# A change to a kernel

A Trainium2 kernel in raw Bass. Each change is traced through the code before it is run; then its result is given, and at the end why.

## The inputs

The reference program's inputs, by name, type and shape:

~~~text
x: float32 [128, 64, 128]
ctx_1024: float32 [128, 64, 128]
mask_BxSxS2_bf1: bool [128, 64, 64]
g_xattn: float32 [4]
g_ffn: float32 [4]
L0_xattn_Wq: float32 [128, 1024]
L0_xattn_Wk: float32 [128, 1024]
L0_xattn_Wv: float32 [128, 1024]
L0_xattn_Wo: float32 [1024, 128]
L0_ffn_W_sw: float32 [128, 8]
L0_ffn_b_sw: float32 [8]
L0_ffn_W1: float32 [8, 128, 512]
L0_ffn_b1: float32 [8, 512]
L0_ffn_W2: float32 [8, 512, 128]
L0_ffn_b2: float32 [8, 128]
L1_xattn_wq: float32 [128, 128]
L1_xattn_bq: float32 [128]
L1_xattn_wk: float32 [128, 128]
L1_xattn_bk: float32 [128]
L1_xattn_wv: float32 [128, 128]
L1_xattn_bv: float32 [128]
L1_xattn_wo: float32 [128, 128]
L1_xattn_bo: float32 [128]
L1_ffn_w1: float32 [512, 128]
L1_ffn_b1: float32 [512]
L1_ffn_w2: float32 [128, 512]
L1_ffn_b2: float32 [128]
L2_xattn_Wq: float32 [128, 128]
L2_xattn_bq: float32 [128]
L2_xattn_Wk: float32 [128, 128]
L2_xattn_bk: float32 [128]
L2_xattn_Wv: float32 [128, 128]
L2_xattn_bv: float32 [128]
L2_xattn_Wo: float32 [128, 128]
L2_xattn_bo: float32 [128]
L2_ffn_router_kernel_DE: float32 [128, 8]
L2_ffn_kernel_gating_EDF: float32 [8, 128, 256]
L2_ffn_kernel_up_EDF: float32 [8, 128, 256]
L2_ffn_kernel_down_EFD: float32 [8, 256, 128]
L3_xattn_Wq: float32 [128, 128]
L3_xattn_bq: float32 [128]
L3_xattn_Wk: float32 [128, 128]
L3_xattn_bk: float32 [128]
L3_xattn_Wv: float32 [128, 128]
L3_xattn_bv: float32 [128]
L3_xattn_Wo: float32 [128, 128]
L3_xattn_bo: float32 [128]
L3_ffn_Wg: float32 [128, 8]
L3_ffn_W1: float32 [8, 128, 512]
L3_ffn_b1: float32 [8, 512]
L3_ffn_W2: float32 [8, 512, 128]
L3_ffn_b2: float32 [8, 128]
~~~

## The kernel

This version passes the check below. Parts that the changes do not touch are left out, as marked.

~~~python
from contextlib import ExitStack
import numpy as np
import concourse.bass as bass
from concourse import mybir
P = 128
ALU = mybir.AluOpType
ACT = mybir.ActivationFunctionType
F32 = mybir.dt.float32
BF16 = mybir.dt.bfloat16
U8 = mybir.dt.uint8
I32 = mybir.dt.int32
U32 = mybir.dt.uint32
# ... lines 13 to 15 left out
TILES = TOKENS // P
# ... lines 17 to 52 left out
class Step:
# ... lines 54 to 56 left out
    def live(self, s):
        return self.i is not None or 0 <= self.t - s < self.items
    def par(self, s, buffers=2):
        return (self.t - s) % buffers
    def item(self, s):
        return self.t - s if self.i is None else self.i * self.unroll + (self.t - s)
    def done(self, s):
        if self.i is None:
            return max(0, min(self.t - s + 1, self.items))
        if s not in self.counts:
            self.counts[s] = self.eng.to_reg(self.i * self.unroll + (self.t - s + 1))
        return self.counts[s]
    def count(self, s):
        if self.i is None:
            return max(0, self.t - s + 1)
        return self.eng.to_reg(self.i * self.unroll + (self.t - s + 1))
# ... lines 73 to 83 left out
def wait(eng, sem, count):
    if not (isinstance(count, int) and count <= 0):
        eng.wait_ge(sem, count)
# ... lines 87 to 143 left out
        g, par, n = self.g, t.par(s), t.done(s)
# ... lines 145 to 164 left out
        self.topv, self.scaled = ph.sb("weigh_topv", [P, T]), ph.sb("weigh_scaled", [P, T])
# ... lines 166 to 188 left out
        done = [0]
# ... lines 190 to 255 left out
class Router:
# ... lines 257 to 270 left out
        self.chosen, self.before, self.of_batch = ph.sb("chosen", wide, BF16), ph.sb("before", [P, EXPERTS], BF16), ph.sb("of_batch", [P, EXPERTS])
# ... lines 272 to 278 left out
        self.sent = [ph.sem(f"sent{k}") for k in range(2)]
# ... lines 280 to 303 left out
    def scatter(self, nc, pool, t, s):
        g, k = self.g, self.tiles
        out = s + 4 + self.nb
        sent_before = t.landed(out + 2, k * self.ks)
        slotted = t.batches(out - self.nb + 1 + (t.t - out) % self.nb, self.nb) if t.live(out) else None
        if t.live(out):
            if self.slots_clear and t.t == out:
# ... lines 311 to 319 stand in the diff
    def add_eps(self, nc, pool, t, s):
# ... lines 321 to 328 left out
    def finish(self, pool, items):
        for k in range(2):
            pool.wait_ge(self.sent[k], 16 * self.tiles * self.ks * items // 2)
    def count(self, nc, pe, t, s, bank):
        tri, ones = self.g.const_bf[:, C_TRI:C_TRI + P], self.g.const_bf[:, C_ONES:C_ONES + P]
        chosen = self.chosen[:, :, :].rearrange("p t e -> p (t e)")
        n = BATCH_TILES * EXPERTS
        nc.tensor.matmul(bank[:, 0:n], tri, chosen, start=True, stop=False)
        for shift in range(EXPERTS, n, EXPERTS):
            nc.tensor.matmul(bank[:, shift:n], ones, chosen[:, 0:n - shift], start=False, stop=False)
        return nc.tensor.matmul(bank[:, 0:n], ones, self.before[:, :].unsqueeze(1).broadcast_to([P, BATCH_TILES, EXPERTS]),
                         start=False, stop=True)
# ... lines 341 to 358 left out
    def dve(self, nc, dve, t, s, updated, n_updated, read, n_read):
# ... lines 360 to 363 left out
        slotted = t.batches(s + 4, self.nb) if batch4 else None
# ... lines 365 to 441 left out
def beats(t, first, n):
    return max(0, min(t - first + 1, n))
def attention_split(nc, g, name, gate_col, wq, bq, wk, bk, wv, bv, wo, bo, kind, mask=None, head=None, stream=None, router=None, weights=None, out=None):
    ITEMS = TILES // 2
    SCALE = float(1.0 / np.sqrt(np.float32(8)))
    HIDE = float(2.0 ** 100)
    folded, stable = kind == "masked", kind == "stable"
    STAT, NORM, TURN, PROJ = 1, 2, 3, 4
    SCORE, PROB, OUT, STREAM = (5, 6, 7, 8) if stable else (5, 7, 8, 9)
    SLOTS_QK, SLOTS_CTX = 4, 8
    LAST = STREAM + 1
    with ExitStack() as ctx:
        ph = Phase(nc, ctx, name)
        head = head and Head(ph, g, head)
        tail = router and Router(ph, g, *router, 2)
# ... lines 457 to 504 left out
        T0 = STREAM
        DEPTH = LAST + 5 if tail else LAST
        XV_BEATS, TURNED_FROM = ITEMS + PROB - TURN, T0 + 2 if folded else OUT
        TURNED_BEATS = (ITEMS + (T0 + 2 if tail else OUT)) - TURNED_FROM
        RANKS_BEATS = ITEMS + 1
        def turns(t):
            return (not folded and t.live(OUT)) or (tail and t.live(T0 + 2))
        def ranks(t):
            return tail and (t.live(T0 + 3) or tail.batch(t, T0 + 4))
# ... lines 514 to 595 left out
        def _(dve):
# ... lines 597 to 637 left out
            def statistics(t):
                if t.live(STAT):
# ... lines 640 to 648 left out
                        last = V.bn_aggr(mv[:, t.par(STAT), tile, :], st[:, t.par(STAT), tile, :])
# ... lines 650 to 656 stand in the diff
                last.then_inc(xn_done, 1)
            def step(t):
                n = t.done(SCORE)
                if t.live(SCORE) and not stable:
                    wait(dve, s_filled, n)
# ... lines 662 to 668 stand in the diff
                    wait(dve, rest_done, n)
                    V.tensor_copy(split[:, :, 1, :], rest[:, :, :]).then_inc(mid_done, 1)
                    wait(dve, mid_done, n)
                    V.tensor_tensor(split[:, :, 2, :], rest[:, :, :], split[:, :, 1, :], ALU.subtract).then_inc(split_done, 1)
# ... lines 673 to 679 stand in the diff
                if t.live(OUT):
                    o = Z[:, 2, 0:288].rearrange("p (h b c) -> p b h c", b=2, c=9)
# ... lines 682 to 696 stand in the diff
                    if t.live(T0 + 3):
# ... lines 698 to 711 stand in the diff
                if not folded:
                    statistics(t)
                if tail:
                    tail.dve(nc, dve, t, T0, wo_drained, t.done(T0), ranks_drained, beats(t.t, T0 + 3, RANKS_BEATS))
# ... lines 716 to 721 left out
        def _(act):
            if stable:
                nc.scalar.preload_act_table_set("natural_log_exp_and_others")
            def step(t):
# ... lines 726 to 740 stand in the diff
                        last.then_inc(q_ready, 1)
                        for j in range(4):
                            last = nc.scalar.activation(k_m[:, t.par(PROJ, SLOTS_QK), j, :], QK[:, 256:512], ACT.Identity,
                                                        bias=bk_masked[:, j:j + 1], scale=g.const[:, C_JMASK + j:C_JMASK + j + 1])
                    last.then_inc(qk_drained, 1)
# ... lines 746 to 749 left out
                if t.live(TURN) or t.live(PROB):
                    wait(act, xv_filled, beats(t.t, TURN, XV_BEATS))
# ... lines 752 to 776 left out
        def _(pe):
# ... lines 778 to 782 left out
            def scores_read(t):
                if not stable:
                    wait(pe, top_done, t.done(SCORE))
            def bank_read(t, r):
                if stable:
                    wait(pe, plus_done, 4 * t.done(PROB) - 3 + r)
# ... lines 789 to 804 stand in the diff
# ... lines 805 to 809 left out
                    for tile in range(2):
                        for b in range(2):
                            for r in range(4):
                                rows = slice(32 * r, 32 * r + 32)
                                seq = slice(128 * tile + 64 * b, 128 * tile + 64 * b + 64)
                                last = nc.tensor.matmul(Z[64 * b:64 * b + 64, r, 256 * tile:256 * tile + 256], k_t[rows, slot, seq],
                                                        q_m[rows, slot, :, seq], start=stable and tile == 0, stop=tile == 1 and not folded)
                    if not folded:
# ... lines 818 to 829 stand in the diff
# ... lines 830 to 833 left out
                        if folded and tile == 0:
                            last.then_inc(scored, 1)
# ... lines 836 to 842 stand in the diff
                                                    hide[:, 1, 2 * t.item(PROB) + tile, :].unsqueeze(1).broadcast_to([P, 4, 64]),
# ... lines 844 to 850 stand in the diff
                                                    hide[:, 0, 2 * t.item(SCORE) + tile, :].unsqueeze(1).broadcast_to([P, 4, 64]),
                                                    start=False, stop=tile == 1)
# ... lines 853 to 860 stand in the diff
                    nc.tensor.matmul(QK[:, 0:256], wq_s[:, :], xn_t[:, t.par(PROJ), :], start=True, stop=True).then_inc(qk_filled, 1)
                if stable:
# ... lines 863 to 869 stand in the diff
                            last = nc.tensor.transpose(XV[:, P * tile:P * tile + P], xn[:, t.par(TURN), tile, :], ident)
                    if t.live(PROB):
# ... lines 872 to 874 left out
                        for tile in range(2):
                            last = nc.tensor.matmul(XV[:, 256 + P * tile:256 + P * tile + P], ctx_t[:, t.par(PROB, SLOTS_CTX), P * tile:P * tile + P],
# ... lines 877 to 886 stand in the diff
                            col = 256 * tile + 64 * (h % 4)
                            last = nc.tensor.matmul(Z[64 * tile:64 * tile + 64, 2, 18 * h:18 * h + 18], term[:, t.par(OUT), h // 4, col:col + 64],
                                                    val[:, t.par(OUT), tile, h, :, :].rearrange("p b c -> p (b c)"), start=True, stop=True)
                    last.then_inc(o_filled, 1)
# ... lines 891 to 901 stand in the diff
                        wait(pe, tail.chosen_done, t.batches(T0 + 4, tail.nb))
                        last = tail.count(nc, pe, t, T0, RANKS[:, 64:128])
# ... lines 904 to 916 stand in the diff
                            last = nc.tensor.transpose(TURNED[:, P * b:P * b + P], ctx_out[:, t.par(OUT), b, :], ident)
                    if tail and t.live(T0 + 2):
                        last = tail.transpose(nc, pe, t, T0, TURNED[:, 256:512])
# ... lines 920 to 930 stand in the diff
# ... lines 931 to 941 left out
                    last.then_inc(wo_filled, 1)
# ... lines 943 to 947 left out
def attention_wide(nc, g, t_in, router, dropped, later):
    ITEMS, DEPTH = TILES, 8
    SCALE = 1.0 / 8.0
    with ExitStack() as ctx:
        ph = Phase(nc, ctx, "l0")
        tail = Router(ph, g, *router, 1)
# ... lines 954 to 965 left out
        S, O = ph.ps("S", [P, 2, 8, 64]), ph.ps("O", [P, 2, 8, 64])
# ... lines 967 to 974 left out
        tail.slots_clear = (filled_first, 16 * FILLS)
# ... lines 976 to 980 left out
        NAMES = "k0 k1 q0 q1 pt0 pt1 v0 v1".split()
        BANK = dict(k0=0, k1=1, q0=2, q1=3, pt0=0, pt1=1, v0=2, v1=0)
        MISC = R[:, 3, :]
        filled = {n: ph.sem(n + "_filled") for n in NAMES}
        drained = {n: ph.sem(n + "_drained") for n in NAMES}
# ... lines 986 to 1018 left out
        def _(pool):
            def step(t):
                n0, n5 = t.done(0), t.done(5)
# ... lines 1022 to 1040 left out
        def _(dve):
# ... lines 1042 to 1047 left out
            def step(t):
                n0, n1, n3, n4, n5, n6 = (t.done(s) for s in (0, 1, 3, 4, 5, 6))
                if t.live(3):
                    wait(dve, filled["k1"], n3)
                    nc.vector.tensor_copy(k_t[:, t.par(3), 4:8, :], R[:, BANK["k1"], :].rearrange("p (c n) -> p c n", c=4)).then_inc(
                        drained["k1"], 1)
                if t.live(5):
# ... lines 1055 to 1067 stand in the diff
                    wait(dve, o_filled, n6)
# ... lines 1069 to 1071 left out
                    last.then_inc(o1_drained, 1)
                if t.live(2) or t.live(7) or t.live(10) or t.live(11) or tail.batch(t, 12):
                    wait(dve, misc_filled, t.count(2))
# ... lines 1075 to 1085 left out
                    last.then_inc(misc_drained, 1)
                updated = min(t.count(2), ITEMS + 10)
                tail.dve(nc, dve, t, 8, misc_drained, updated, misc_drained, updated)
                if t.live(10):
                    wait(dve, tail.xn_done, t.done(10))
                    wait(dve, mix_stored[t.par(10)], t.landed(12))
                    nc.vector.scalar_tensor_tensor(mixed[:, t.par(10), :], g.xn[:, t.item(10), :], g.gate[:, 4:5], g.x[:, t.item(10), :],
# ... lines 1093 to 1099 stand in the diff
                if t.live(0):
# ... lines 1101 to 1106 left out
        def _(act):
            def step(t):
                n3, n4, n5, n6 = (t.done(s) for s in range(3, 7))
                def copy_out(name, count, out, scale=1.0):
                    wait(act, filled[name], count)
# ... lines 1112 to 1123 left out
                if t.live(6):
# ... lines 1125 to 1128 left out
                    last.then_inc(o0_drained, 1)
                if t.live(4):
                    flat = prob[:, t.par(4, 4), :, :, :].rearrange("p h a k -> p (h a k)")
                    wait(act, s_drained, n4)
# ... lines 1133 to 1136 left out
        def _(pe):
# ... lines 1138 to 1155 stand in the diff
                        last.then_inc(filled[name], 1)
                if t.live(6):
# ... lines 1158 to 1166 stand in the diff
                                                       prob[:, t.par(6, 4), 4 * c + k, :, :].rearrange("p a k -> p (a k)"), ident)
                        last.then_inc(filled[f"pt{c}"], 1)
                if t.live(5):
# ... lines 1170 to 1188 stand in the diff
                                rows = slice(64 * h, 64 * h + 64)
                                last = nc.tensor.matmul(S[64 * b:64 * b + 64, h, k, :], q_t[rows, t.par(4), k, 64 * b:64 * b + 64],
# ... lines 1191 to 1201 stand in the diff
                                rows, side = slice(64 * h, 64 * h + 64), 64 * (h ^ b)
                                last = nc.tensor.matmul(O[side:side + 64, h, k, :], val[rows, t.par(6), b, k, :],
# ... lines 1204 to 1211 stand in the diff
                    if t.live(10):
                        last = tail.transpose(nc, pe, t, 8, MISC[:, 2 * P:3 * P])
# ... lines 1214 to 1221 stand in the diff
                                                        out_t[:, t.par(7), k, b, :], wo_s[:, b, k, :], start=k == 0, stop=k == 7)
# ... lines 1223 to 1225 left out
                    last.then_inc(misc_filled, 1)
            pe.wait_ge(ready, 1)
            pipeline(pe, ITEMS, DEPTH + 5, step, UNROLL)
def experts(nc, g, name, slots, rows, w1, b1, w2, b2, kind, gate_col):
    dynamic, gated = kind == "silu", kind == "relu"
    ITEMS = TOP2_TILES if dynamic else SLOT_TILES
    DEPTH, XS = 5, 4
    FC = 2 if dynamic else 4
    C = ERF_C if kind == "gelu" else 1.0
    XN, TOKEN, FIRST, LOGITS = (c - (R_XN if dynamic else 0) for c in (R_XN, R_TOKEN, R_FIRST, R_LOGITS))
    with ExitStack() as ctx:
# ... lines 1237 to 1252 left out
        h_filled = [ph.sem(f"h_filled{c}") for c in range(4)]
        h_drained = [ph.sem(f"h_drained{c}") for c in range(4)]
        gate_ready = [ph.sem(f"gate_ready{c}") for c in range(2)]
# ... lines 1256 to 1264 left out
        def _(sp):
            def step(t):
                n3, n4 = t.done(3), t.done(4)
# ... lines 1268 to 1294 left out
                if t.live(2):
                    e = expert(2)
                    wait(sp, y_drained, n4)
# ... lines 1298 to 1303 left out
        def _(pool):
# ... lines 1305 to 1312 stand in the diff
            pool.wait_ge(go, 1)
# ... lines 1314 to 1317 left out
        def _(dve):
# ... lines 1319 to 1321 left out
            def step(t):
                n1, n2, n3 = t.done(1), t.done(2), t.done(3)
# ... lines 1324 to 1387 left out
        def _(act):
            def step(t):
                n2, n3 = t.done(2), t.done(3)
                if t.live(2):
# ... lines 1392 to 1394 left out
                    for c in range(FC):
# ... lines 1396 to 1399 left out
                        else:
                            wait(act, b1_ready, n2)
                            nc.scalar.activation(hid[:, t.par(2), c, :], H[:, c, :], ACT.Gelu if kind == "gelu" else ACT.Relu,
                                                 bias=b1_scaled[:, t.par(2), c:c + 1], scale=C).then_inc(h_drained[c], 1)
# ... lines 1404 to 1406 left out
        def _(pe):
            def step(t):
                n1, n2, n3, n4 = (t.done(s) for s in range(1, 5))
                w1_landed = t.landed(2, 1 if dynamic else 2)
                w2_landed = t.landed(3, 1 if dynamic else 2)
                if t.live(2):
                    for c in range(4):
# ... lines 1414 to 1431 stand in the diff
                        for c in range(FC):
                            last = nc.tensor.matmul(Y[:, P * k:P * k + P], hid[:, t.par(3), c, P * k:P * k + P],
                                                    w2_s[:, t.par(3), c, :], start=c == 0, stop=c == FC - 1)
                    last.then_inc(y_filled, 1)
            pe.wait_ge(go, 1)
            pipeline(pe, ITEMS, DEPTH, step)
def bitlinear_ffn(nc, g, t_in):
    ITEMS, DEPTH, RING = TILES // 2, 12, 8
    gate_col = 5
    with ExitStack() as ctx:
# ... lines 1442 to 1470 left out
        def roots(t):
            return max(0, min(t, ROOTS))
        def scales(t):
            return max(0, min(t - 2, SCALES))
# ... lines 1475 to 1482 left out
        def _(pool):
            G_ = nc.gpsimd
            def step(t):
# ... lines 1486 to 1488 left out
                wait(pool, rooted, roots(t.t - 1))
                G_.tensor_scalar(mean[:, 0:2], mv[:, t.par(1, RING), :, 1], LN_EPS, None, ALU.add).then_inc(means, 1)
                if t.t >= 3:
                    x_root = root[:, (t.t - 2) % RING, 0:2]
                    wait(pool, rooted, roots(t.t - 2))
                    G_.tensor_tensor(square[:, :], x_root, x_root, ALU.mult).then_inc(squared, 1)
                    wait(pool, h_ssq, t.done(8))
                    G_.tensor_scalar(mean[:, 4:6], ssq[:, t.par(8, 4), :], 1.0 / FF, LN_EPS, ALU.mult, ALU.add).then_inc(means, 1)
                    pool.wait_ge(squared, scales(t.t))
                    G_.tensor_tensor(square[:, :], square[:, :], mv[:, t.par(3, RING), :, 1], ALU.mult).then_inc(widened, 1)
# ... lines 1499 to 1506 stand in the diff
                    wait(pool, x_big, t.done(3))
                    wait(pool, h_big, t.done(8))
                    wait(pool, scaled, scales(t.t - 1))
                    G_.tensor_tensor(unit[:, :], big[:, t.t % 4, :], root[:, slot, 2:6], ALU.mult).then_inc(unit_part, 1)
                    pool.wait_ge(unit_part, scales(t.t))
                    G_.tensor_scalar(unit[:, :], unit[:, :], 1e-5, 1.0 / 127.0, ALU.max, ALU.mult).then_inc(unit_done, 1)
# ... lines 1513 to 1523 stand in the diff
                step(Step(pool, ITEMS, t))
        @block.vector
        def _(dve):
# ... lines 1527 to 1554 left out
            dve.wait_ge(ready, 1)
# ... lines 1556 to 1579 stand in the diff
                    wait(dve, stats_part, t.done(0))
                    for k in range(2):
                        last = V.bn_aggr(mv[:, t.par(0, RING), k, :], st[:, t.par(0), k, :])
# ... lines 1583 to 1603 stand in the diff
                    last.then_inc(h_read, 1)
                if t.live(11):
                    wait(dve, y_read, t.done(11))
                    xs = g.x[:, t.item(11) * 2:t.item(11) * 2 + 2, :]
                    V.tensor_tensor(xs, xs, term[:, :, :], ALU.add).then_inc(y_added, 1)
# ... lines 1609 to 1611 left out
        def _(act):
            act.wait_ge(ready, 1)
            def step(t):
                if t.live(4):
                    wait(act, scaled, scales(t.t - 1))
                    wait(act, xt_filled, t.done(6))
                    for k in range(2):
                        last = nc.scalar.activation(x_round[:, t.par(4), k, :], xn[:, t.par(4, 4), k, :], ACT.Identity, bias=magic[:, :],
                                                    scale=mult[:, (t.t - 1) % RING, k:k + 1])
# ... lines 1621 to 1644 stand in the diff
                    last.then_inc(h_ssq, 1)
# ... lines 1646 to 1648 left out
        def _(pe):
# ... lines 1650 to 1653 left out
            def step(t):
                if t.live(6):
                    wait(pe, xt_drained, t.done(6))
                    wait(pe, h_read, t.done(7))
                    for k in range(2):
                        last = nc.tensor.matmul(H[:, k, :], xq_t[:, t.par(6), k, :], w_q[0][:, :], start=True, stop=True)
# ... lines 1660 to 1666 stand in the diff
                if t.live(10):
                    wait(pe, h_rounded, t.done(10))
                    wait(pe, ht_drained, t.done(11))
                    for k in range(8):
# ... lines 1671 to 1678 stand in the diff
                    last.then_inc(y_filled, 1)
# ... lines 1680 to 1764 left out
~~~

## The check

Each version is built for the chip and then run in the instruction-level simulator with its race detector on. The run must end, and the outputs must be finite and agree with the reference within bounds. A version can fail by a data race, a semaphore race, a deadlock, NaN or inf, wrong values, a read of memory that it has not written, or a refusal by the build. The simulator fills memory that was never written with NaN and refuses most reads of bytes that still belong to an earlier tile.

## Change 1, to the kernel above

~~~diff
--- before.py
+++ after.py
@@ -311,9 +311,9 @@
                 pool.wait_ge(*self.slots_clear)
             for tile in range(t.item(out) * k, t.item(out) * k + k):
                 for c in range(self.ks):
-                    wait(pool, self.put_done, slotted)
-                    wait(pool, self.xn_done, t.done(out))
-                    wait(pool, self.sent[t.par(out)], sent_before)
+                    if c == 0 and tile % k == 0:
+                        wait(pool, self.put_done, slotted)
+                        wait(pool, self.sent[t.par(out)], sent_before)
                     pool.indirect_dma_start(
                         self.slots, bass.IndirectOffsetOnAxis(ap=g.put[c][:, tile:tile + 1], axis=0), g.row[:, tile, self.sent_cols], None,
                         bounds_check=self.slots.shape[0] - 1, oob_is_err=False).then_inc(self.sent[t.par(out)], 16)
@@ -650,7 +650,8 @@
                     last.then_inc(stats_done, 1)
             def normalise(t):
                 wait(dve, rstd_done, t.done(NORM))
-                wait(dve, xv_filled, beats(t.t - 1, TURN, XV_BEATS))
+                if not t.live(OUT if stable else SCORE):
+                    wait(dve, xv_filled, beats(t.t - 1, TURN, XV_BEATS))
                 for tile in range(2):
                     last = V.tensor_scalar(xn[:, t.par(NORM), tile, :], g.x[:, t.item(NORM) * 2 + tile, :],
                                            mv[:, t.par(NORM), tile, 0:1], rstd[:, t.par(NORM), tile:tile + 1], ALU.subtract, ALU.mult)
@@ -662,7 +663,6 @@
                     V.tensor_reduce(top[:, :, :].rearrange("p r a -> p (r a)"), X[:, :, :].rearrange("p r (a k) -> p (r a) k", k=64),
                                     AX.X, ALU.max).then_inc(top_done, 1)
                     wait(dve, top_done, n)
-                    wait(dve, top_filled, t.done(SCORE + 1))
                     V.tensor_copy(split[:, :, 0, :], top[:, :, :]).then_inc(hi_done, 1)
                     wait(dve, hi_done, n)
                     V.tensor_tensor(rest[:, :, :], top[:, :, :], split[:, :, 0, :], ALU.subtract).then_inc(rest_done, 1)
@@ -673,7 +673,6 @@
                 if t.live(PROB) and stable:
                     for r in range(4):
                         wait(dve, relu_done, 4 * t.done(PROB) - 3 + r)
-                        wait(dve, o_filled, t.done(PROB + 2))
                         V.tensor_scalar(prob_t[:, t.par(PROB), r, :], Z[:, r, :], 0.0, None, ALU.max).then_inc(plus_done, 1)
                 if folded:
                     statistics(t)
@@ -682,15 +681,12 @@
                     wait(dve, o_filled, t.done(OUT))
                     V.reciprocal(recip[:, :, :], o[:, :, :, 8]).then_inc(recip_done, 1)
                     wait(dve, recip_done, t.done(OUT))
-                    if folded:
-                        wait(dve, wo_filled, t.done(OUT + 2))
-                    else:
-                        wait(dve, turned_filled, beats(t.t - 2, TURNED_FROM, TURNED_BEATS))
                     V.tensor_tensor(ctx_out[:, t.par(OUT), :, :].rearrange("p b (h c) -> p b h c", c=8), o[:, :, :, 0:8],
                                     recip[:, :, :].unsqueeze(3).broadcast_to([P, 2, 16, 8]), ALU.mult).then_inc(o_drained, 1)
                 if ranks(t):
-                    wait(dve, ranks_filled, beats(t.t, T0 + 3, RANKS_BEATS))
-                    if not stable:
+                    if stable or not t.live(SCORE):
+                        wait(dve, ranks_filled, beats(t.t, T0 + 3, RANKS_BEATS))
+                    else:
                         wait(dve, top_filled, n)
                     if tail.batch(t, T0 + 4):
                         last = tail.read_counts(nc, RANKS[:, 64:128])
@@ -698,14 +694,14 @@
                         last = tail.read_scores(nc, t, T0, RANKS[:, 0:16])
                     last.then_inc(ranks_drained, 1)
                 if t.live(SCORE) and not stable:
-                    wait(dve, top_filled, n)
-                    wait(dve, p_filled, t.done(SCORE + 2))
+                    if not ranks(t):
+                        wait(dve, top_filled, n)
                     V.tensor_tensor(top_d[:, t.par(SCORE), :, :], TOP.unsqueeze(1).broadcast_to([P, 8, P]),
                                     g.const[:, C_AMASK:C_AMASK + 8].unsqueeze(2).broadcast_to([P, 8, P]), ALU.mult).then_inc(diag_done, 1)
                 update(t)
                 if t.live(PROB) and stable:
+                    wait(dve, plus_done, 4 * t.done(PROB))
                     wait(dve, prob_done, t.done(PROB))
-                    wait(dve, plus_done, 4 * t.done(PROB))
                     V.tensor_tensor(soft[:, t.par(PROB), :, :], soft[:, t.par(PROB), :, :], prob_t[:, t.par(PROB), :, :], ALU.add).then_inc(joined, 1)
                 if t.live(NORM):
                     normalise(t)
@@ -726,15 +722,14 @@
                 n = t.done(PROB)
                 if t.live(PROB):
                     for r in range(4):
-                        wait(act, p_filled, n)
-                        wait(act, o_filled, t.done(PROB + 2))
+                        if r == 0:
+                            wait(act, p_filled, n)
                         if stable:
                             nc.scalar.activation(soft[:, t.par(PROB), r, :], Z[:, r, :], ACT.Relu, scale=-1.0).then_inc(relu_done, 1)
                         else:
                             nc.scalar.activation(prob_t[:, t.par(PROB), r, :], Z[:, r, :], ACT.Exp).then_inc(prob_done, 1)
                 if t.live(PROJ):
                     wait(act, qk_filled, t.done(PROJ))
-                    wait(act, p_filled, t.done(PROJ + SLOTS_QK))
                     nc.scalar.activation(k_t[:, t.par(PROJ, SLOTS_QK), :], QK[:, 256:512], ACT.Identity, bias=bk_s[:, :])
                     last = nc.scalar.activation(q_t[:, t.par(PROJ, SLOTS_QK), :], QK[:, 0:256], ACT.Identity, bias=bq_scaled[:, :], scale=SCALE)
                     if not stable:
@@ -789,16 +784,16 @@
                 else:
                     wait(pe, prob_done, 4 * t.done(PROB) - 3 + r)
             def step(t):
+                wait(pe, xv_drained, beats(t.t - 1, TURN, XV_BEATS))
+                wait(pe, o_drained, t.done(OUT + 1))
                 if t.live(PROB):
                     slot = t.par(PROB, SLOTS_QK)
                     wait(pe, q_masked[slot], 4 * reused(t, PROB, SLOTS_QK))
-                    if stable:
-                        wait(pe, plus_done, 4 * t.done(PROB + 1))
-                    else:
-                        wait(pe, diag_done, t.done(PROB))
-                        wait(pe, qk_drained, t.done(PROJ + 1))
-                    wait(pe, xv_drained, beats(t.t - 1, TURN, XV_BEATS))
-                    wait(pe, o_drained, t.done(OUT + 1))
+                    if not t.live(OUT + 1):
+                        if stable:
+                            wait(pe, plus_done, 4 * t.done(PROB + 1))
+                        else:
+                            wait(pe, diag_done, t.done(PROB))
                     if not stable:
                         for tile in range(2):
                             for b in range(2):
@@ -818,12 +813,11 @@
                         last.then_inc(p_filled, 1)
                 if t.live(SCORE) and not stable:
                     slot = t.par(SCORE, SLOTS_QK)
-                    wait(pe, qk_drained, t.done(SCORE))
-                    wait(pe, diag_done, t.done(SCORE + 1))
-                    wait(pe, wo_drained, t.done(STREAM + 1))
+                    if t.live(STREAM + 1):
+                        wait(pe, wo_drained, t.done(STREAM + 1))
+                    else:
+                        wait(pe, diag_done, t.done(SCORE + 1))
                     wait(pe, turned_drained, beats(t.t - 1, TURNED_FROM, TURNED_BEATS))
-                    if tail:
-                        wait(pe, ranks_drained, beats(t.t - 1, T0 + 3, RANKS_BEATS))
                     for tile in range(2):
                         for b in range(2):
                             for r in range(4):
@@ -836,7 +830,6 @@
                     if not folded:
                         last.then_inc(s_filled, 1)
                 if folded and t.live(PROB):
-                    pe.wait_ge(hidden, 2)
                     for tile in range(2):
                         for r in range(4):
                             last = nc.tensor.matmul(Z[:, r, 256 * tile:256 * tile + 256], g.const_bf[:, C_IDENT:C_IDENT + P],
@@ -844,7 +837,8 @@
                                                     start=False, stop=tile == 1)
                     last.then_inc(p_filled, 1)
                 if folded and t.live(SCORE):
-                    pe.wait_ge(hidden, 2)
+                    if t.t == SCORE:
+                        pe.wait_ge(hidden, 2)
                     for tile in range(2):
                         for r in range(4):
                             last = nc.tensor.matmul(X[:, r, 256 * tile:256 * tile + 256], g.const_bf[:, C_IDENT:C_IDENT + P],
@@ -853,8 +847,6 @@
                     last.then_inc(s_filled, 1)
                 if t.live(PROJ):
                     wait(pe, ctx_in[t.par(PROJ, SLOTS_CTX)], reused(t, PROJ, SLOTS_CTX))
-                    wait(pe, xv_drained, beats(t.t - 1, TURN, XV_BEATS))
-                    wait(pe, qk_drained, t.done(PROJ + 1))
                     if not stable:
                         bank_read(t, 0)
                     nc.tensor.matmul(QK[:, 256:512], wk_s[:, :], ctx_t[:, t.par(PROJ, SLOTS_CTX), :], start=True, stop=True)
@@ -863,7 +855,6 @@
                     stream_out(t)
                 if t.live(TURN) or t.live(PROB):
                     bank_read(t, 1)
-                    wait(pe, xv_drained, beats(t.t - 1, TURN, XV_BEATS))
                     if t.live(TURN):
                         wait(pe, xn_done, t.done(TURN))
                         for tile in range(2):
@@ -877,10 +868,11 @@
                                                     wv_s[:, :], start=not folded, stop=not folded or tile == 1)
                     last.then_inc(xv_filled, 1)
                 if t.live(OUT):
-                    wait(pe, joined if stable else prob_done, t.done(OUT) if stable else 4 * t.done(OUT))
-                    wait(pe, xv_drained, beats(t.t - 1, TURN, XV_BEATS))
+                    if not stable and not t.live(PROB):
+                        wait(pe, prob_done, 4 * t.done(OUT))
+                    if stable and not t.live(TURN):
+                        wait(pe, joined, t.done(OUT))
                     bank_read(t, 2)
-                    wait(pe, o_drained, t.done(OUT + 1))
                     term = soft if stable else prob_t
                     for h in range(16):
                         for tile in range(2):
@@ -891,11 +883,10 @@
                 if not stable:
                     stream_out(t)
                 if ranks(t):
-                    scores_read(t)
-                    wait(pe, turned_drained, beats(t.t - 1, TURNED_FROM, TURNED_BEATS))
-                    wait(pe, ranks_drained, beats(t.t - 1, T0 + 3, RANKS_BEATS))
-                    if not stable:
-                        wait(pe, diag_done, t.done(SCORE + 1))
+                    if stable or not t.live(SCORE):
+                        wait(pe, turned_drained, beats(t.t - 1, TURNED_FROM, TURNED_BEATS))
+                        if not t.live(STREAM):
+                            wait(pe, ranks_drained, beats(t.t - 1, T0 + 3, RANKS_BEATS))
                     if t.live(T0 + 3):
                         last = tail.score(nc, pe, t, T0, RANKS[:, 0:16])
                     if tail.batch(t, T0 + 4):
@@ -904,13 +895,11 @@
                     last.then_inc(ranks_filled, 1)
                 if t.live(SCORE) and not stable:
                     wait(pe, split_done, t.done(SCORE))
-                    if tail:
-                        wait(pe, ranks_drained, beats(t.t - 1, T0 + 3, RANKS_BEATS))
                     nc.tensor.matmul(TOP, split[:, :, :, :].rearrange("p r s a -> p (r s a)"), g.const_bf[:, C_IDENT:C_IDENT + P],
                                      start=True, stop=True).then_inc(top_filled, 1)
                 if turns(t):
-                    scores_read(t)
-                    wait(pe, turned_drained, beats(t.t - 1, TURNED_FROM, TURNED_BEATS))
+                    if not ranks(t) and (stable or not t.live(SCORE)):
+                        wait(pe, turned_drained, beats(t.t - 1, TURNED_FROM, TURNED_BEATS))
                     if not folded and t.live(OUT):
                         wait(pe, o_drained, t.done(OUT))
                         for b in range(2):
@@ -920,11 +909,12 @@
                     last.then_inc(turned_filled, 1)
             def stream_out(t):
                 if t.live(STREAM):
-                    scores_read(t)
-                    wait(pe, wo_drained, t.done(STREAM + 1))
-                    if not folded:
-                        wait(pe, turned_drained, beats(t.t - 1, TURNED_FROM, TURNED_BEATS))
-                    wait(pe, o_drained, t.done(STREAM))
+                    if not stable and t.live(SCORE):
+                        scores_read(t)
+                    else:
+                        wait(pe, wo_drained, t.done(STREAM + 1))
+                        if not folded:
+                            wait(pe, turned_drained, beats(t.t - 1, TURNED_FROM, TURNED_BEATS))
                     if folded:
                         for tile in range(2):
                             nc.tensor.matmul(WO[:, tile, :], ones_bf, bias_rows[:, 1, :], start=True, stop=False)
@@ -1055,13 +1045,11 @@
                     wait(dve, prob_ready, n5)
                     nc.vector.tensor_reduce(total[:, :, :], prob[:, t.par(5, 4), :, :, :], AX.X, ALU.add).then_inc(total_done, 1)
                     wait(dve, total_done, n5)
-                    wait(dve, scaled, t.done(7))
                     nc.vector.reciprocal(recip[:, t.par(5), :, :], total[:, :, :]).then_inc(recip_done, 1)
                 if t.live(4):
                     wait(dve, s_filled, n4)
                     nc.vector.tensor_reduce(top[:, :, :], S[:, :, :, :], AX.X, ALU.max).then_inc(top_done, 1)
                     wait(dve, top_done, n4)
-                    wait(dve, filled["pt1"], t.done(8))
                     nc.vector.tensor_tensor(prob[:, t.par(4, 4), :, :, :].rearrange("p h a k -> p a h k"), S[:, :, :, :],
                                             top[:, :, :].unsqueeze(3).broadcast_to([P, 2, 8, 64]), ALU.subtract).then_inc(s_drained, 1)
                 if t.live(6):
@@ -1093,7 +1081,6 @@
                                                    ALU.mult, ALU.add).then_inc(mix_done, 1)
                 if t.live(1):
                     wait(dve, rstd_done, n1)
-                    wait(dve, misc_filled, t.count(3))
                     nc.vector.tensor_scalar(xn[:, t.par(1), :].unsqueeze(1), g.x[:, bass.ds(t.item(1), 1), :],
                                             mv[:, t.par(1), 0:1], rstd[:, t.par(1):t.par(1) + 1],
                                             ALU.subtract, ALU.mult).then_inc(xn_done, 1)
@@ -1138,18 +1125,18 @@
             def step(t):
                 n3, n4, n5, n6, n7 = (t.done(s) for s in range(3, 8))
                 ranks_next = tail.batch(t, 12)
+                if n6:
+                    wait(pe, drained["v1"], n6)
+                elif t.live(3):
+                    wait(pe, drained["q1"], n4)
                 if t.live(3):
                     for c, (name, w) in enumerate((("k0", wk_s), ("k1", wk_s), ("q0", wq_s), ("q1", wq_s))):
                         if c == 0:
                             wait(pe, ctx_in[t.par(3, 4)], ctx_landed(t, 3))
-                            wait(pe, drained["v1"], n6)
                         if c == 1:
-                            wait(pe, drained["pt1"], n7)
+                            wait(pe, drained["k1"], n4)
                         if c == 2:
                             wait(pe, misc_drained, t.count(3))
-                            wait(pe, drained["v0"], n6)
-                        if t.i is None:
-                            wait(pe, drained[name], n4)
                         for k in range(4):
                             moving = ctx_t[:, t.par(3, 4), :] if c < 2 else xn_t[:, t.par(3), :]
                             last = nc.tensor.matmul(R[:, BANK[name], P * k:P * k + P], w[:, 4 * (c % 2) + k, :], moving, start=True, stop=True)
@@ -1158,9 +1145,6 @@
                     for c in range(2):
                         if c == 0:
                             wait(pe, scaled, n6)
-                            wait(pe, drained["v1"], n6)
-                        else:
-                            wait(pe, drained["pt1"], n7)
                         wait(pe, drained[f"k{c}"], n3)
                         for k in range(4):
                             last = nc.tensor.transpose(R[:, BANK[f"pt{c}"], P * k:P * k + P],
@@ -1170,19 +1154,16 @@
                     for b in range(2):
                         if b == 0:
                             wait(pe, drained["q0"], n3)
-                            wait(pe, drained["v0"], n6)
                         else:
-                            wait(pe, drained["k0"], n3)
                             wait(pe, drained["pt0"], n6)
-                            wait(pe, drained["v1"], n6)
                         for h in range(2):
                             last = nc.tensor.matmul(R[64 * h:64 * h + 64, BANK[f"v{b}"], :], ctx_t[:, t.par(5, 4), 64 * b:64 * b + 64],
                                                     wv_s[:, h, :], start=True, stop=True)
                         last.then_inc(filled[f"v{b}"], 1)
                 if t.live(4):
-                    wait(pe, drained["q1"], n4)
-                    wait(pe, drained["k1"], n4)
-                    wait(pe, s_drained, n5)
+                    if not t.live(3):
+                        wait(pe, drained["k1"], n4)
+                        wait(pe, s_drained, n5)
                     for k in range(8):
                         for b in range(2):
                             for h in range(2):
@@ -1191,11 +1172,10 @@
                                                         k_t[rows, t.par(4), k, 64 * b:64 * b + 64], start=True, stop=True)
                     last.then_inc(s_filled, 1)
                 if t.live(6):
-                    wait(pe, drained["pt0"], n6)
                     wait(pe, drained["pt1"], n6)
-                    wait(pe, drained["v1"], n6)
                     wait(pe, o0_drained, n7)
-                    wait(pe, o1_drained, n7)
+                    if not t.live(3):
+                        wait(pe, o1_drained, n7)
                     for k in range(8):
                         for b in range(2):
                             for h in range(2):
@@ -1204,8 +1184,10 @@
                                                         prob_t[rows, k, 64 * b:64 * b + 64], start=True, stop=True)
                     last.then_inc(o_filled, 1)
                 if t.live(2) or t.live(7) or t.live(10) or t.live(11) or ranks_next:
-                    wait(pe, drained["q1"], n3)
-                    wait(pe, misc_drained, t.count(3))
+                    if not t.live(6):
+                        wait(pe, drained["q1"], n3)
+                    if not t.live(3):
+                        wait(pe, misc_drained, t.count(3))
                     if t.live(2):
                         wait(pe, xn_done, t.done(2))
                         last = nc.tensor.transpose(MISC[:, 0:P], xn[:, t.par(2), :], ident)
@@ -1214,8 +1196,9 @@
                     if t.live(11):
                         last = tail.score(nc, pe, t, 8, MISC[:, 3 * P:3 * P + 8])
                     if t.live(7):
-                        wait(pe, o0_drained, n7)
-                        wait(pe, o1_drained, n7)
+                        if not t.live(6):
+                            wait(pe, o0_drained, n7)
+                            wait(pe, o1_drained, n7)
                         for k in range(8):
                             for b in range(2):
                                 last = nc.tensor.matmul(MISC[64 * b:64 * b + 64, P:2 * P],
@@ -1305,8 +1288,8 @@
             def step(t):
                 if t.live(4):
                     for k in range(SUB):
-                        wait(pool, y_drained, t.done(4))
-                        wait(pool, idx_ready, t.done(4))
+                        if k == 0:
+                            wait(pool, y_drained, t.done(4))
                         pool.indirect_dma_start(rows, bass.IndirectOffsetOnAxis(ap=idx[:, t.par(4, XS), k:k + 1], axis=0),
                                                 y[:, t.par(4), k, :], None, bounds_check=rows.shape[0] - 1, oob_is_err=False).then_inc(
                             stored[t.par(4)], 16)
@@ -1414,18 +1397,22 @@
                         if c == 0:
                             wait(pe, xt_drained, n2)
                             wait(pe, w1_in[t.par(2)], w1_landed)
-                        wait(pe, gate_ready[c] if dynamic and c < 2 else h_drained[c], n3)
+                        if c == (2 if dynamic else 0):
+                            wait(pe, h_drained[3], n3)
+                        if dynamic and c == 0:
+                            wait(pe, gate_ready[1], n3)
                         nc.tensor.matmul(H[:, c, :], w1_s[:, t.par(2), c, :], xs_t[:, t.par(2), :],
                                          start=True, stop=True).then_inc(h_filled[c], 1)
                 if t.live(1):
                     wait(pe, x_in[t.par(1, XS)], x_landed(t, 1))
-                    wait(pe, xt_drained, n2)
+                    if not t.live(2):
+                        wait(pe, xt_drained, n2)
                     for k in range(SUB):
                         last = nc.tensor.transpose(X[:, P * k:P * k + P], xs[:, t.par(1, XS), k, XN:XN + D], g.const[:, C_IDENT:C_IDENT + P])
                     last.then_inc(xt_filled, 1)
                 if t.live(3):
-                    for c in range(FC):
-                        wait(pe, h_drained[c + (2 if dynamic else 0)], n3)
+                    if not t.live(2):
+                        wait(pe, h_drained[3], n3)
                     wait(pe, w2_in[t.par(3)], w2_landed)
                     wait(pe, y_drained, n4)
                     for k in range(SUB):
@@ -1499,8 +1486,6 @@
                     pool.wait_ge(widened, scales(t.t))
                     G_.tensor_scalar(mean[:, 2:4], square[:, :], LN_EPS, None, ALU.add).then_inc(means, 1)
                 pool.wait_ge(means, roots(t.t) + 2 * scales(t.t))
-                wait(pool, xn_done, t.done(9))
-                wait(pool, mult_done, scales(t.t - RING))
                 G_.tensor_tensor(root[:, slot, cols], mean[:, cols], g.neg_half[:, cols], ALU.pow).then_inc(rooted, 1)
                 if t.t >= 3:
                     pool.wait_ge(rooted, roots(t.t))
@@ -1513,11 +1498,7 @@
                     pool.wait_ge(unit_done, scales(t.t))
                     G_.tensor_tensor(inv[:, :], unit[:, :], neg_one[:, :], ALU.pow).then_inc(inverted, 1)
                     pool.wait_ge(inverted, scales(t.t))
-                    wait(pool, x_rounded, t.done(11))
-                    wait(pool, h_rounded, t.done(16))
                     G_.tensor_tensor(mult[:, slot, :], root[:, slot, 2:6], inv[:, :], ALU.mult).then_inc(mult_done, 1)
-                    wait(pool, h_read, t.done(11))
-                    wait(pool, y_read, t.done(16))
                     G_.tensor_tensor(deq[:, slot, :], unit[:, :], w_scale[:, :, :].rearrange("p n k -> p (n k)"), ALU.mult).then_inc(scaled, 1)
             pool.wait_ge(ready, 1)
             for t in range(1, ITEMS + 8):
@@ -1556,24 +1537,21 @@
             def step(t):
                 if t.live(8):
                     wait(dve, hid_done, t.done(8))
-                    wait(dve, unit_part, scales(t.t - 4))
                     V.tensor_reduce(big[:, t.t % 4, 2:4], hid[:, t.par(8, 4), :, :], AX.X, ALU.max, apply_absolute_value=True).then_inc(h_big, 1)
                 if t.live(2):
                     wait(dve, rooted, roots(t.t - 1))
-                    wait(dve, x_rounded, t.done(6))
+                    if not t.live(8):
+                        wait(dve, x_rounded, t.done(6))
                     for k in range(2):
                         last = V.tensor_scalar(xn[:, t.par(2, 4), k, :].unsqueeze(1), g.x[:, t.item(2) * 2 + k:t.item(2) * 2 + k + 1, :],
                                                mv[:, t.par(2, RING), k, 0:1], root[:, (t.t - 1) % RING, k:k + 1], ALU.subtract, ALU.mult)
                     last.then_inc(xn_done, 1)
                 if t.live(0):
-                    wait(dve, scaled, scales(t.t - 5))
-                    wait(dve, xn_done, t.done(8))
                     for k in range(2):
                         last = V.bn_stats(st[:, t.par(0), k, :], g.x[:, t.item(0) * 2 + k:t.item(0) * 2 + k + 1, :])
                     last.then_inc(stats_part, 1)
                 if t.live(2):
                     wait(dve, xn_done, t.done(2))
-                    wait(dve, unit_part, scales(t.t - 3))
                     V.tensor_reduce(big[:, (t.t + 1) % 4, 0:2], xn[:, t.par(2, 4), :, :], AX.X, ALU.max,
                                     apply_absolute_value=True).then_inc(x_big, 1)
                 if t.live(0):
@@ -1583,21 +1561,21 @@
                     last.then_inc(stats_done, 1)
                 if t.live(5):
                     wait(dve, xt_filled, t.done(5))
-                    wait(dve, h_filled, t.done(7))
                     V.tensor_scalar(xq_t[:, t.par(5), :, :], XT[:, 0:256].rearrange("p (k n) -> p k n", k=2), -MAGIC, None,
                                     ALU.add).then_inc(xt_drained, 1)
                 if t.live(11):
                     wait(dve, y_filled, t.done(11))
-                    wait(dve, scaled, scales(t.t - 3))
-                    wait(dve, y_added, t.done(12))
+                    if not t.live(2):
+                        wait(dve, scaled, scales(t.t - 3))
+                        wait(dve, y_added, t.done(12))
                     for k in range(2):
                         last = V.scalar_tensor_tensor(term[:, k, :], Y[:, P * k:P * k + P], deq[:, (t.t - 3) % RING, 2 + k:3 + k],
                                                       b2_s[:, :], ALU.mult, ALU.add)
                     last.then_inc(y_read, 1)
                 if t.live(6):
                     wait(dve, h_filled, t.done(6))
-                    wait(dve, scaled, scales(t.t - 3))
-                    wait(dve, hid_done, t.done(8))
+                    if not t.live(2):
+                        wait(dve, scaled, scales(t.t - 3))
                     for k in range(2):
                         last = V.scalar_tensor_tensor(pre[:, t.par(6), k, :], H[:, k, :], deq[:, (t.t - 3) % RING, k:k + 1],
                                                       b1_s[:, :], ALU.mult, ALU.add)
@@ -1621,24 +1599,19 @@
                     last.then_inc(x_rounded, 1)
                 if t.live(10):
                     wait(act, ht_filled, t.done(10))
-                    wait(act, y_filled, t.done(12))
                     nc.scalar.activation(hq_t[:, t.par(10), :, :], HT[:, :, :], ACT.Identity, bias=neg_magic[:, :]).then_inc(ht_drained, 1)
                 if t.live(7):
                     wait(act, h_read, t.done(7))
-                    wait(act, h_rounded, t.done(11))
-                    wait(act, h_big, t.done(11))
                     nc.scalar.activation(hid[:, t.par(7, 4), :, :], pre[:, t.par(7), :, :], ACT.Gelu).then_inc(hid_done, 1)
                 if t.live(9):
-                    wait(act, scaled, scales(t.t - 1))
-                    wait(act, ht_filled, t.done(11))
+                    if not t.live(4):
+                        wait(act, scaled, scales(t.t - 1))
                     for k in range(2):
                         last = nc.scalar.activation(h_round[:, t.par(9), k, :], hid[:, t.par(9, 4), k, :], ACT.Identity, bias=magic[:, :],
                                                     scale=mult[:, (t.t - 1) % RING, 2 + k:3 + k])
                     last.then_inc(h_rounded, 1)
                 if t.live(7):
                     wait(act, hid_done, t.done(7))
-                    wait(act, h_ssq, t.done(8))
-                    wait(act, means, roots(t.t - 3) + 2 * scales(t.t - 3))
                     for k in range(2):
                         last = nc.scalar.activation(h_square[:, k, :], hid[:, t.par(7, 4), k, :], ACT.Square,
                                                     accum_out=ssq[:, t.par(7, 4), k:k + 1])
@@ -1660,7 +1633,6 @@
                     last.then_inc(h_filled, 1)
                 if t.live(5):
                     wait(pe, x_rounded, t.done(5))
-                    wait(pe, xt_drained, t.done(6))
                     for k in range(2):
                         last = nc.tensor.transpose(XT[:, P * k:P * k + P], x_round[:, t.par(5), k, :], ident)
                     last.then_inc(xt_filled, 1)
@@ -1671,8 +1643,10 @@
                         last = nc.tensor.transpose(HT[:, k, :], h_round[:, t.par(10), k // 4, P * (k % 4):P * (k % 4) + P], ident)
                     last.then_inc(ht_filled, 1)
                 if t.live(11):
-                    wait(pe, ht_drained, t.done(11))
-                    wait(pe, y_read, t.done(12))
+                    if not t.live(10):
+                        wait(pe, ht_drained, t.done(11))
+                    if not t.live(6):
+                        wait(pe, y_read, t.done(12))
                     for k in range(8):
                         last = nc.tensor.matmul(Y[:, P * (k // 4):P * (k // 4) + P], hq_t[:, t.par(11), k, :],
                                                 w_q[1][:, P * (k % 4):P * (k % 4) + P], start=k % 4 == 0, stop=k % 4 == 3)
~~~

### Trace

1. The hunks, in order.
- `scatter`: `xn_done` dropped; `put_done` and `sent` waited once per item.
- Split attention, DVE: conditional `xv_filled`; waits dropped before `split`, `prob_t`, `ctx_out`, `top_d`; `ranks_filled` or `top_filled` chosen by branch; two waits swapped.
- Split, ACT: `p_filled` only at `r == 0`; `o_filled` and the `p_filled` guard of `k_t` dropped.
- Split, PE: `xv_drained` and `o_drained` hoisted; many waits on Z, QK, XV, RANKS, TOP, TURNED and WO dropped or conditional; `hidden` waited once.
- Wide attention: waits dropped on `recip`, `prob`, `xn`, banks 0 to 3 of R, S and O.
- Experts: `idx_ready` dropped, H waits merged.
- Bitlinear: reuse waits dropped on all engines.
No buffer, shape or operand changes. The Trainium skill (PSUM page) says matmuls start and complete in program order and the other engine queues are strict FIFO; the arguments below use that for completed later increments.

2. `scatter`. For k=2, item 3 gives tiles 6 and 7; `tile % k == 0` with `c == 0` holds at tile 6, the first DMA. Both thresholds were the same for all DMAs of the item, so nothing later asks for more. Does `g.row` still have a producer wait? The slots of a batch come from ranks of tiles whose normalised rows PE transposed, so `put_done` follows `xn_done` by data flow. The put lines are left out; the printed counts agree.

3. Split `normalise`. At t=10, `xn` slot 0 (item 8) was last used by item 6, turned by PE at t=9. In the non-stable kind DVE has already waited `s_filled` of t=10, issued by PE after all of beat 9. In the stable kind `o_filled` of t=10 does it. Beats before SCORE or OUT keep the old wait. Closed.

4. DVE reuse. `split` at t: last read by the TOP matmul of t-1, whose `top_filled` DVE awaited at t-1 in either branch. `top_d` at t=12: item 7 goes to the slot of item 5, which PROB reads on PE at t=12 too. Is that read over? DVE has `top_filled` of t=12, and TOP comes after PROB in PE's beat. `ctx_out`: `o_filled` of t follows the transposes or stream matmuls of t-1, and the slot was last needed by t-1 at the latest. Stable `prob_t`: `relu_done` follows `p_filled` of t, after OUT of t-1, which follows `joined` of t-2.

5. RANKS against TOP. With SCORE live, PE issues ranks before TOP, so `top_filled` covers both before DVE reads `RANKS`. With SCORE dead or stable, `ranks_filled` remains.

6. ACT. `p_filled` of t comes after OUT of t-1, the last reader of the `soft` or `prob_t` slot (at t=10 non-stable, item 3 replaces item 1, read by OUT at t=9). `k_t` has four slots: at t=12 item 8 replaces item 4, read by PROB at t=11; `qk_filled` of t=12 is later.

7. PE top of beat. Could the hoist deadlock? Both counts concern t-1, produced from PE fills of t-1; no cycle. Does `xv_drained` imply `qk_drained` of t-1? In the ACT beat the QK copies precede `wait(act, xv_filled, ...)`; the drains after that line are left out. At t=5: `beats(4, 3)` is 2, and ACT's beat 4 drained QK first. `diag_done` of t-2 precedes `o_drained` of t-1 on DVE; stable `plus_done` of t-1 precedes it too. At t=7 and 8 non-stable, OUT+1=9 is dead, so `diag_done` stays.

8. PE SCORE. With STREAM+1 live (t>=10), `wo_drained` of t-1 replaces `diag_done` and `ranks_drained`. `update(t)` stands after ranks and diagonal on DVE, so its increment covers them, its body being left out. Ranks begin at t=12, so t<10 loses nothing. `hidden` is awaited at t=5, before every PROB use.

9. PE OUT, ranks, turns, stream. Non-stable OUT with PROB live: `bank_read(t, 2)` waits 4d-1, above 4(d-1). Without PROB the full count stays. Stable with TURN live: `xn_done` came from `normalise` of t-1, which follows `joined`. Ranks with SCORE live: `stream_out` precedes and calls `scores_read`; STREAM is live for all t from 9 to ITEMS+8, so no beat is missed. At t=ITEMS+5 SCORE is dead and `wo_drained` of t-1 covers the last DVE reads. Turns after SCORE follow `split_done`. When STREAM ends, `ranks_drained` is explicit.

10. Wide, DVE. `recip` at t: its slot's item t-7 was scaled before the transposes of stage 6 at t-1, and DVE awaited `o_filled` of that item at t-1. `prob` slot of item t-8 was transposed at t-2, covered likewise. `xn`: `misc_filled` of `count(2)` is awaited earlier in the same beat whenever t>=2.

11. Wide, PE. DVE visibly drains only k1, O's second part and MISC, and Pool cannot read PSUM, so k0, q0, q1, pt0, pt1, v0 and v1 fall to ACT, one FIFO; its order is left out, the fill order being k0, q0, q1, pt0, pt1, v0, v1. At t=5 no v1 exists yet: `n6` is 0 and q1 of item 1 is awaited, covering k0 and q0 in that order. v1's bank 0 at t=5 needs k0 of t=5: q0's wait at `b == 0` covers it. At t=6 and on, `drained["v1"]` covers v0. pt1 of t-1 was awaited by PE's own stage 6. S: `misc_drained` at `count(3)` is 3 at t=5, DVE's beats 2 to 4, after `s_drained` of beat 4; O's second part likewise. MISC against q1: pt1 of this beat covers q1.

12. Experts. Outside silu, ACT drains `c` in order, so `h_drained[3]` covers the others; for silu `gate_ready[1]` guards the first two and `h_drained[3]` is awaited at c=2. Stage 3 without stage 2 waits explicitly. Does `y_drained` imply `idx_ready`? Both producers are left out; the printed lines neither refute nor prove it.

13. Bitlinear Pool. `root` slot of t-8 was read by xn at t-7; Pool's `x_big` wait at t-1 is later. Pool's own `mult` is covered by `scaled` of t-2. `mult` and `deq`: `h_big` of item t-8 follows ACT's beat t-1 and DVE's earlier beats. At t=16, slot 0 was last read at t=9 (ACT) and t=11 (DVE).

14. Bitlinear DVE. `big` needs Pool's unit of t-4: `rooted` at t-1, or after stage 2 ends `scaled` at `scales(t-4)` from beat t-1. `x_big` needs unit of t-3, before `rooted` of t-1. `pre`: `hid_done` at `done(8)` is awaited at the top of the beat. `term`, `xq_t` and `mv` close the same way.

15. Bitlinear ACT and PE. `ssq` reuse needs Pool's t-3; `scaled` of t-1 is awaited in stage 4 or stage 9. `hid`: `h_read` of t-1 covers DVE's t-3. `h_round`: stage 10's `ht_filled` covers t-1. `Y`: `h_read` of t-1 follows `y_read` of t-1 on DVE. `XT`: stage 6 awaits `xt_drained` first.

16. Weighing. Every removal traced is implied by a kept wait. The riskiest new access is PE's R banks in wide attention, closed by `wait(pe, drained["v1"], n6)` with ACT's FIFO; `idx_ready` is the unproved one. A pass is the forecast.

Verdict before the run: it passes the check (chance of passing: 80 in 100).

### Result

The version passed the check. It also gave the right result on a Trainium2 chip.

## Why change 1 passed

A near version failed with a data race:

~~~text
PsumBankConflict: PSUM bank conflict (core 0): PE WRITE(l2_X) and the earlier DVE READ(l2_X) both use PSUM bank 0, partitions 0-31, and nothing orders them: the earlier instruction is DVE instruction #3318 and engine PE is only synchronized with DVE instructions through #3316.
Prior Instruction I-25247 : DVE TensorCopy out=[dt.float32@row_set+15268:[[17152, 128], [268, 2], [1, 8]]] in=[dt.float32@l2_X_set+256:[[2048, 128], [1, 16]]]  update:S[l2_ranks_drained]++1
[cut]
~~~

From that version to this one:

~~~diff
--- before.py
+++ after.py
@@ -886,5 +886,5 @@
                     if stable or not t.live(SCORE):
                         wait(pe, turned_drained, beats(t.t - 1, TURNED_FROM, TURNED_BEATS))
-                        if not t.live(STREAM + 1):
+                        if not t.live(STREAM):
                             wait(pe, ranks_drained, beats(t.t - 1, T0 + 3, RANKS_BEATS))
                     if t.live(T0 + 3):
~~~

The easiest place to break is PE's reuse of `RANKS` just after the stream ends. While STREAM is live, `stream_out(t)` has already run in the beat. It waits either `wo_drained` at `t.done(STREAM + 1)` or, in the non-stable kinds with SCORE live, through `scores_read`. At t = ITEMS+STREAM, STREAM is dead but STREAM+1 is still live, and `tail.score` still runs. `stream_out` waits for nothing there. The last `wo_drained` wait, one beat earlier, asked for ITEMS-1, which reaches only to beat t-2.

The line that holds is `if not t.live(STREAM):` with `wait(pe, ranks_drained, beats(t.t - 1, T0 + 3, RANKS_BEATS))`. The near version tested `STREAM + 1` and so skipped this wait at that single beat. Its message names a DVE TensorCopy of 16 columns at offset 256 of `l2_X`, incrementing `l2_ranks_drained`: the read in `tail.read_scores`. PE was synchronized only through #3316, and the read is #3318. The message gives the PE write's tensor, `l2_X`, but not its instruction; likely it is that beat's write to `RANKS`.

The deciding rule, from the message, is that PE may write a quadrant of a bank only once ordered after DVE's read of the same bank and quadrant. The PSUM page gives the chip rule: two engines on one bank and quadrant at once collide. The near version's behaviour on a chip: not run.

The trace in hindsight. Step 9 decided it: "When STREAM ends, ranks_drained is explicit" names the wait that the near version skips at one beat, though the beat was not worked out.

Step 11 is false in "DVE visibly drains only k1, O's second part and MISC": DVE also reads S and increments `s_drained`, as the step's later words on S show. Step 13 is too wide in "follows ACT's beat t-1": ACT increments `hid_done` before stage 9 of that beat, so stage 9 is covered only to t-2, which is still well past the read at t-7.

Step 12's "ACT drains `c` in order" rests on left-out lines for silu. Steps 8 and 9 rest on the unseen body of `update`, step 2 on unseen put lines, step 7 on ACT's unseen XV drains, and step 11 on ACT's unseen drain order. The simulator pass settles these doubts, `idx_ready` among them, for the simulated run; the chip run gave the right result.

To carry over. When a wait is dropped because another semaphore implies it, compare the exact beats in which the substitute is really awaited with those in which the access runs, above all the first beat after the substitute's stage ends.
